# A change to a kernel

A Trainium2 kernel in raw Bass. Each change is traced through the code before it is run; then its result is given, and at the end why.

## The inputs

The reference program's inputs, by name, type and shape:

~~~text
x: float32 [2, 1024, 256]
ctx_1024: float32 [2, 64, 256]
mask_Bx1xSxS2_bk1: bool [2, 1, 1024, 64]
L0_attn_WQ: float32 [16, 16, 256]
L0_attn_WK: float32 [16, 16, 256]
L0_attn_WV: float32 [16, 16, 256]
L0_attn_WO: float32 [16, 256, 16]
L0_xattn_Wq: float32 [256, 256]
L0_xattn_bq: float32 [256]
L0_xattn_Wk: float32 [256, 256]
L0_xattn_bk: float32 [256]
L0_xattn_Wv: float32 [256, 256]
L0_xattn_bv: float32 [256]
L0_xattn_Wo: float32 [256, 256]
L0_xattn_bo: float32 [256]
L0_ffn_input_ids: int32 [2, 128]
L0_ffn_gate_w: float32 [16, 256]
L0_ffn_gate_b: float32 [16]
L0_ffn_w13: float32 [16, 256, 256]
L0_ffn_w2: float32 [16, 256, 128]
L0_ffn_w13_s: float32 [256, 256]
L0_ffn_w2_s: float32 [256, 128]
~~~

## The kernel

This version passes the check below. Parts that the changes do not touch are left out, as marked.

~~~python
from contextlib import ExitStack
import concourse.bass as bass
from concourse import mybir
F32 = mybir.dt.float32
F32R = mybir.dt.float32r
BF16 = mybir.dt.bfloat16
U8 = mybir.dt.uint8
I32 = mybir.dt.int32
U32 = mybir.dt.uint32
ALU = mybir.AluOpType
ACT = mybir.ActivationFunctionType
AX = mybir.AxisListType
P = 128
B, S, D, H, DH = 2, 1024, 256, 16, 16
KC = D // P
T = B * S
NT = T // P
TB = S // P
S2 = 64
E, TOPK, INTER = 16, 4, 128
XR = D + E + TOPK + 1
REGION = T + P
# ... lines 23 to 28 stand in the diff
SCALE = DH ** -0.5
NEG = -1e30
MASKED = -4e15
HG = 4
NG = B * H // HG
GB = H // HG
VW = DH + 1
HS = 32
SPLIT_Q = (0, 1, 2, 0, 1, 0)
SPLIT_K = (0, 0, 0, 1, 1, 2)
KR = len(SPLIT_Q) * DH
# ... lines 40 to 52 stand in the diff
        _w = min(CH, P * (_i + 1) - CH * _c)
        if _w > 0:
# ... lines 55 to 57 left out
B_JOBS = [(c, j, pr) for c in range(NC) for j in range((c + 1) * CH // P) for pr in range(2)]
# ... lines 59 to 93 left out
def vector_order(g):
# ... lines 95 to 97 left out
    m = out.index(("M", 0))
    early = [s for s in out[:m] if s[0] == "A2"]
# ... lines 100 to 107 stand in the diff
    for step in range(2 * NT + LAGS["I"]):
        for kind, lag in LAGS.items():
# ... lines 110 to 123 left out
        for kind, after, c in SHARED_STEPS:
# ... lines 125 to 130 left out
        for kind, b in (("U", s + 2), ("T", s + 4), ("H", s + 1), ("D", s)):
# ... lines 132 to 134 left out
def build(nc, a, out, qk_parts, l_dram, slots, sums_of, marks):
    with ExitStack() as ctx:
        def sb(name, shape, dt):
            return ctx.enter_context(nc.sbuf_tensor(name, shape, dt))
        def sem(name):
            return ctx.enter_context(nc.semaphore(name))
        def wait(eng, s, value):
            if not isinstance(value, int) or value > 0:
                eng.wait_ge(s, value)
# ... lines 144 to 149 left out
        xT = sb("x_T", [P, KC, T], F32)
# ... lines 151 to 158 left out
        vg_flat = vg[:].rearrange("p u t h v -> p (u t h v)")
# ... lines 160 to 166 stand in the diff
        temps = sb("temps", [P, 6144], F32)
# ... lines 168 to 173 left out
        on_mem = sb("o_norm", [P, NG * S], F32)
# ... lines 175 to 182 left out
        sg = ct[:, 0:1024].rearrange("p (u s) -> p u s", u=2)
# ... lines 184 to 196 stand in the diff
        w_mem = sb("w_o1_xqkv", [P, 2048], F32)
        wo1 = w_mem[:, 0:512].rearrange("p (c n) -> p c n", c=GB // 2)
        wxq, wxk, wxv = (w_mem[:, 512 * i:512 * i + 512].rearrange("p (c n) -> p c n", c=KC) for i in (1, 2, 3))
        used = [0]
# ... lines 201 to 206 stand in the diff
        bk = sb("b_k", [P, 2], F32)
        gw = sb("gate_w", [P, KC, E], F32)
# ... lines 209 to 211 left out
        identf = sb("ident_f", [P, P], F32)
# ... lines 213 to 229 left out
        biased_mem = over_w(NT * (E + TOPK))
# ... lines 231 to 235 left out
        comb = over_w(NT * E).rearrange("p (t e) -> p t e", t=NT)
        mpick = over_w(NT * E // 2).bitcast(BF16).rearrange("p (t e) -> p t e", t=NT)
        msum = over_w(NGR * E // 2).bitcast(BF16).rearrange("p (q e) -> p q e", q=NGR)
        mtile = over_w(E)
        vrow = over_w(GMAX * E).rearrange("p (t e) -> p t e", t=GMAX)
        rtop = over_w(NT * 8).rearrange("p (t e) -> p t e", t=NT)
        ridx = over_w(NT * TOPK).bitcast(I32).rearrange("p (t k) -> p t k", t=NT)
# ... lines 243 to 251 stand in the diff
        assert used[0] <= 2048
        brow = onehot[:, E:E + 1]
        ctmp = rtop.rearrange("p t e -> p (t e)")[:, 0:XB4 * E].rearrange("p (u e) -> p u e", u=XB4)
        later = rtop.rearrange("p t e -> p (t e)")[:, XB4 * E:XB4 * (E + TOPK)].rearrange("p (u k) -> p u k", u=XB4)
        place = rtop.rearrange("p t e -> p (t e)")[:, XB4 * (E + TOPK):XB4 * (E + TOPK + 1)]
        above = biased_mem[:, 0:E * E].rearrange("p (e i) -> p e i", e=E)
        tabrow = picked_mem[0:2, 0:P].bitcast(I32)
        ones = nmx[:].rearrange("p c h i -> p (c h i)").bitcast(BF16)
        slot_base = nm[:].rearrange("p u n -> p (u n)")[:, 0:2 * E].bitcast(BF16)
        earlier = causA
        assert stacks_at == vg_at + 4 * 3072 and temps_at == stacks_at + 4 * 20480
# ... lines 263 to 266 left out
        s13s = nc.alloc_sbuf_tensor_at("s13_split", [P, 2, KC * 2 * INTER], F32R, offset=temps_at + 4 * 4096)
# ... lines 268 to 271 left out
        xs_h = nc.alloc_sbuf_tensor_at("x_high", [P, KC, T], F32R, offset=on_at)
        xs_l = nc.alloc_sbuf_tensor_at("x_low", [P, KC, T], F32R, offset=xT_at)
# ... lines 274 to 278 left out
        ps = ctx.enter_context(nc.psum_tensor("ps", [P, 8, CH], F32))
# ... lines 280 to 294 left out
        l_spread = [sem(f"l_spread{u}") for u in range(2)]
        b_ready, b_exp, pv_done, o_kept, l_moved, l_recip, o_done, vg_ready = (
            sem(n) for n in ("b_ready", "b_exp", "pv_done", "o_kept", "l_moved", "l_recip", "o_done", "vg_ready"))
        y_ready, ln_in, ln_chain, ln_pow, ln_done, xT_ready, xT_kept = (
            sem(n) for n in ("y_ready", "ln_in", "ln_chain", "ln_pow", "ln_done", "xT_ready", "xT_kept"))
        kv_ready, kv_kept, mask_ready, xq_ready, xq_kept = (
            sem(n) for n in ("kv_ready", "kv_kept", "mask_ready", "xq_ready", "xq_kept"))
        xs_ready, xs_max, xs_sub, xp_exp, xpT_ready, xpT_kept, xo_recip, xo_norm, xoT_ready = (
# ... lines 303 to 309 stand in the diff
        scattered = [sem(f"scattered{q}") for q in range(NGR)]
        tab_out, tab_in, rows_in, padded = (sem(n) for n in ("tab_out", "tab_in", "rows_in", "padded"))
        ln_shift = sem("ln_shift")
        w_hi, w_lo, xs_hi, xs_lo, h_hi, h_lo = (sem(n) for n in ("w_hi", "w_lo", "xs_hi", "xs_lo", "h_hi", "h_lo"))
        g_ready, g_silu, h_done, moe_y, y_added = (
            sem(n) for n in ("g_ready", "g_silu", "h_done", "moe_y", "y_added"))
        xb_in = [sem(f"block_in{u}") for u in range(XB)]
        xb_T, xb_hi, xb_lo, gu_ready, gu_silu, hb_done, hb_T, hb_hi, hb_lo, yb_ready, c_ready = (
# ... lines 318 to 324 stand in the diff
        V_BANKS = (6, 7, 6, 7, 6, 2, 3, 4)
        QK = [(b, o, t) for b in range(B) for o in range(2) for t in range(2)]
# ... lines 327 to 339 left out
        P1_DVE += [_tail[2]] + _tail[:2] + _tail[3:]
# ... lines 341 to 347 stand in the diff
            return (1, b // 4 + 1) if b % 4 == 3 else (0, b + 1 - (b + 1) // 4)
        KV_TILES = (5, 15)
# ... lines 350 to 358 left out
        def _(sp):
# ... lines 360 to 434 left out
            for i in range(4):
                some = slice(4 * i, 4 * i + 4)
                sp.dma_start(w13r[:, some, 1], a["w13"][:, some]).then_inc(ld_we[i], 16)
                sp.dma_start(w2r[:, some, 1], a["w2"][:, some]).then_inc(ld_we[i], 16)
            sp.dma_start(consts, a["consts"]).then_inc(ld_const, 16)
# ... lines 440 to 443 left out
            sp.wait_ge(o_scaled, NG)
# ... lines 445 to 469 stand in the diff
                if b % XB4 == 0:
                    upto = min(b + XB4, NBK)
                    _, four = nc.values_load_multi_w_load_instructions(
                        tabrow[1:2, b:upto], engines=[mybir.EngineType.SP], min_val=0, max_val=ROWS - P,
# ... lines 474 to 481 stand in the diff
                                 sums_of[0:TOPK * T].rearrange("(k p j) d -> p k j d", k=TOPK, p=P)
# ... lines 483 to 488 left out
        def _(pool):
# ... lines 490 to 549 left out
            def w_low(e):
                pool.wait_ge(w_hi, 2 * e + 2)
                for raw, high, low in zip(raw_of(e), part_of(e, 0), part_of(e, 1)):
# ... lines 553 to 559 stand in the diff
                power(t)
# ... lines 561 to 565 left out
            for kind, n in XO:
# ... lines 567 to 577 left out
                if kind == "C":
                    q, t, k = n
                    if (t, k) == (FIRST[q], 0):
                        pool.wait_ge(r_index, q + 1)
                        pool.wait_ge(r_comb, q + 1)
                        pool.wait_ge(ln_done, NT + FIRST[q + 1])
                    pool.indirect_dma_start(
                        slots, bass.IndirectOffsetOnAxis(ridx[:, t, k:k + 1].bitcast(U32), 0),
                        xe[:, t, :], None).then_inc(scattered[q], 16)
            for b in range(NBK):
# ... lines 588 to 594 stand in the diff
                act.wait_ge(qk_ready, n + 1)
# ... lines 596 to 598 left out
                nc.scalar.activation(parts[:, n % 2, 0, :], src, ACT.Copy).then_inc(part_a, 1)
# ... lines 600 to 650 left out
            def shared(c):
                act.wait_ge(g_ready, c + 1)
                wait(act, h_done, c - 1)
                nc.scalar.activation(sg[:, c % 2, :], ps[:, c % 2, :], ACT.Silu).then_inc(g_silu, 1)
                act.wait_ge(h_done, c + 1)
                wait(act, moe_y, c - 1)
                if c == 0:
                    act.wait_ge(xo_ready, 2 * NT)
                if c == 1:
                    act.wait_ge(y_ready, 2 * NT)
                nc.scalar.activation(hs[c % 2][:, 0], hT[:, c % 2, :], ACT.Copy).then_inc(h_hi, 1)
            def x_high(c):
                act.wait_ge(xT_kept, NT + 4 * c + 4)
# ... lines 664 to 669 stand in the diff
                    if n >= 2:
# ... lines 671 to 690 left out
                if kind == "X":
                    act.wait_ge(xT_ready, NT + n + 1)
                    nc.scalar.activation(xT[:, :, P * n:P * n + P],
                                         ps[:, 7, 0:D].rearrange("p (c s) -> p c s", c=KC),
                                         ACT.Copy).then_inc(xT_kept, 1)
                if kind == "L":
                    act.wait_ge(r_logit, n + 1)
                    size = GROUPS[n]
                    nc.scalar.activation(score[:, FIRST[n]:FIRST[n + 1], :],
                                         ps[:, 7, D:D + size * E].rearrange("p (t e) -> p t e", t=size),
                                         ACT.Exp, scale=-1.0).then_inc(r_kept, 1)
                    for c in CHUNKS_OF[n]:
# ... lines 703 to 715 stand in the diff
                    if b >= 3:
                        act.wait_ge(gu_ready, b - 2)
                    else:
                        act.wait_ge(g_ready, 4)
                    nc.scalar.activation(xsp[b % 3][:, 0].rearrange("p k s -> p (k s)"), ps[:, b % 2, 0:D],
                                         ACT.Copy).then_inc(xb_hi, 1)
# ... lines 722 to 728 left out
                if kind == "H":
# ... lines 730 to 732 left out
                    else:
                        act.wait_ge(moe_y, 4)
                    nc.scalar.activation(hsp[:, b % 3, 0], ps[:, 4 + b % 2, 0:P], ACT.Copy).then_inc(hb_hi, 1)
# ... lines 736 to 744 stand in the diff
                wait(act, ln_shift, NT + c)
# ... lines 746 to 751 left out
        def _(dve):
# ... lines 753 to 756 left out
            def group(g, order):
                for kind, n in order:
                    if kind in ("A", "A2"):
# ... lines 760 to 764 left out
                        nc.vector.tensor_reduce(nmx[:, c, h0:h0 + nh, i],
                                                ps[:, A_BANKS[n % 3], 0:w * nh].rearrange("p (h k) -> p h k", h=nh),
                                                axis=AX.X, op=ALU.max, negate=True).then_inc(a_max, 1)
# ... lines 768 to 836 left out
            for t in range(NT + 1):
                if KV_TILES[0] <= t < KV_TILES[1]:
                    span = KV_TILES[1] - KV_TILES[0]
                    at = t - KV_TILES[0]
# ... lines 841 to 859 left out
            def link(instruction, n=1):
                instruction.then_inc(r_chain, 1)
                steps[0] += n
                dve.wait_ge(r_chain, steps[0])
            def norm_shift(n, slot):
# ... lines 865 to 870 stand in the diff
                    dve.wait_ge(filled, 12)
                dve.wait_ge(r_kept, q + 1)
# ... lines 873 to 909 left out
            def slot_rows(q):
# ... lines 911 to 914 left out
                link(nc.vector.tensor_tensor(vrow[:, 0:size], rank, mpick[:, tiles], ALU.mult))
# ... lines 916 to 948 stand in the diff
                dve.wait_ge(r_logit, GROUP_OF[c][-1] + 1)
                nc.vector.tensor_tensor(xs_l[:, :, CH * c:CH * c + CH], xT[:, :, CH * c:CH * c + CH],
                                        xs_h[:, :, CH * c:CH * c + CH], ALU.subtract).then_inc(xs_lo, 1)
            def shared(c):
                dve.wait_ge(g_silu, c + 1)
                wait(dve, h_hi, c - 1)
                wait(dve, h_lo, c - 1)
                nc.vector.tensor_tensor(hT[:, c % 2, :], ps[:, 2 + c % 2, :], sg[:, c % 2, :],
                                        ALU.mult).then_inc(h_done, 1)
                dve.wait_ge(h_hi, c + 1)
                wait(dve, moe_y, c - 1)
                nc.vector.tensor_tensor(hs[c % 2][:, 1], hT[:, c % 2, :], hs[c % 2][:, 0],
                                        ALU.subtract).then_inc(h_lo, 1)
            def add_shared(c):
                dve.wait_ge(moe_y, c + 1)
                for q in GROUP_OF[c]:
                    dve.wait_ge(scattered[q], 16 * TOPK * GROUPS[q])
                for i in range(4):
                    t = 4 * c + i
                    nc.vector.tensor_tensor(x[:, t, :], y_of(c, i), x[:, t, :], ALU.add).then_inc(y_added, 1)
            for kind, n in XO:
# ... lines 970 to 1002 left out
                if kind == "I":
# ... lines 1004 to 1022 stand in the diff
                at, blocks = XB4 * g % XB, slice(XB4 * g, XB4 * g + n)
                link(nc.vector.tensor_tensor(ctmp[:, 0:n], xblk[:, at:at + n, D:D + E], ohb[:, blocks, 0:E], ALU.mult))
                link(nc.vector.reduce_sum(cblk[:, blocks], ctmp[:, 0:n], axis=AX.X))
                link(nc.vector.tensor_tensor(later[:, 0:n], xblk[:, at:at + n, D + E:D + E + TOPK],
                                             own[:, blocks].unsqueeze(2).to_broadcast([P, n, TOPK]), ALU.is_gt))
# ... lines 1028 to 1035 stand in the diff
                    if b >= 3:
                        dve.wait_ge(gu_ready, b - 2)
                    nc.vector.tensor_tensor(xsp[b % 3][:, 1].rearrange("p k s -> p (k s)"), ps[:, b % 2, 0:D],
                                            xsp[b % 3][:, 0].rearrange("p k s -> p (k s)"),
# ... lines 1040 to 1045 stand in the diff
                        dve.wait_ge(hb_T, b - 2)
                    else:
                        dve.wait_ge(h_hi, 4)
                        dve.wait_ge(h_lo, 4)
                    nc.vector.tensor_tensor(hblk[:, b % 3, :], ps[:, 2 + b % 2, INTER:2 * INTER], gsil[:, b % 3, :],
                                            ALU.mult).then_inc(hb_done, 1)
                if kind == "H":
                    dve.wait_ge(hb_hi, b + 1)
                    nc.vector.tensor_tensor(hsp[:, b % 3, 1], ps[:, 4 + b % 2, 0:P], hsp[:, b % 3, 0],
                                            ALU.subtract).then_inc(hb_lo, 1)
# ... lines 1056 to 1064 stand in the diff
                dve.wait_ge(ld_acc[c], 32)
                dve.wait_ge(y_added, 4 * c + 4)
                nc.vector.tensor_tensor(x[:, tiles], x[:, tiles], accb[:, 0, tiles], ALU.add).then_inc(acc_in, 1)
# ... lines 1068 to 1104 left out
        def _(pe):
# ... lines 1106 to 1220 left out
            for t in range(NT + 4):
# ... lines 1222 to 1237 left out
                if s >= 0 and s % 4 == 3:
                    pe.wait_ge(xT_kept, s + 1)
                    for o in range(2):
                        if s >= 4:
                            pe.wait_ge(xq_kept, s // 4 * 2 + o - 1)
                        for k in range(KC):
# ... lines 1244 to 1261 stand in the diff
                    for n, (hp, wp) in enumerate(PASSES):
                        last = nc.tensor.matmul(y_of(c, i), hs[c % 2][:, hp, P * i:P * i + P], s2s[:, wp],
                                                start=(i % 2 == 0 and n == 0), stop=(n == 2),
                                                skip_group_check=True)
                last.then_inc(moe_y, 1)
            oT_turned, ranked = [0], [0]
            def ranks(q):
# ... lines 1269 to 1271 left out
                    pe.wait_ge(ld_const, 48)
# ... lines 1273 to 1278 stand in the diff
                for i in range(size - 1):
# ... lines 1280 to 1282 left out
                if q:
                    nc.tensor.matmul(rank, ones, msum[:, q - 1].unsqueeze(1).to_broadcast([P, size, E]),
# ... lines 1285 to 1291 stand in the diff
            pe.wait_ge(ln_in, NT)
            pe.wait_ge(xT_kept, NT)
            pe.wait_ge(kv_kept, 20)
# ... lines 1295 to 1297 left out
            for kind, n in XO:
# ... lines 1299 to 1314 left out
                if kind == "V":
# ... lines 1316 to 1319 left out
                    for r in range(4):
                        at = 2 * VW * (4 * o + r)
# ... lines 1322 to 1348 left out
                if kind == "L":
                    pe.wait_ge(xT_kept, NT + FIRST[n + 1])
                    pe.wait_ge(xT_kept, NT + tiles)
                    logits = n + 1
                    for t in range(FIRST[n], FIRST[n + 1]):
                        at = D + E * (t - FIRST[n])
                        for k in range(KC):
                            last = nc.tensor.matmul(ps[:, 7, at:at + E], xT[:, k, P * t:P * t + P],
# ... lines 1357 to 1374 stand in the diff
            for kind, b in BLOCKS:
                if kind == "T":
                    pe.wait_ge(xb_in[b % XB], 16 * (b // XB + 1))
# ... lines 1378 to 1388 stand in the diff
                            tabrow[0:1, b:upto], engines=[mybir.EngineType.PE], min_val=0, max_val=E - 1,
                            skip_runtime_bounds_check_because="clamped by VectorE")
                        expert.update(zip(range(b, upto), four))
                if kind == "U":
# ... lines 1393 to 1398 stand in the diff
                            last = nc.tensor.matmul(ps[:, 2 + b % 2, 0:D], xsp[b % 3][:, xp, k, :],
                                                    w13s[:, bass.ds(expert[b], 1), wp, at:at + 2 * INTER],
                                                    start=(k == 0 and n == 0), stop=(k == KC - 1 and n == 2))
                    last.then_inc(gu_ready, 1)
                if kind == "H":
                    pe.wait_ge(hb_done, b + 1)
                    if b >= 2:
# ... lines 1406 to 1411 stand in the diff
                    if b >= 2:
# ... lines 1413 to 1415 left out
                    else:
                        pe.wait_ge(xT_kept, 2 * NT)
                        pe.wait_ge(r_kept, NGR)
# ... lines 1419 to 1436 left out
def kernel(**inputs):
# ... lines 1438 to 1467 left out
    row, col = np.arange(P)[:, None], np.arange(P)[None, :]
# ... lines 1469 to 1473 left out
    base[0], base[1], base[2] = T * np.arange(E), P * np.arange(E), 1
    data["slot_base"] = base.reshape(P, 4 * E).astype(bf)
# ... lines 1476 to 1482 stand in the diff
    nc = bacc.Bacc("TRN2", target_bir_lowering=False, num_devices=1)
# ... lines 1484 to 1491 left out
    slots = nc.dram_tensor("expert_slots", (ROWS, XR), F32, kind="Internal").ap()
    sums_of = nc.dram_tensor("expert_outputs", (TOPK * T + (2 * E - 1) * P, D), F32, kind="Internal").ap()
    marks = nc.dram_tensor("block_marks", (NBK + 1, E + 1), F32, kind="Internal").ap()
# ... lines 1495 to 1498 left out
~~~

## The check

Each version is built for the chip and then run in the instruction-level simulator with its race detector on. The run must end, and the outputs must be finite and agree with the reference within bounds. A version can fail by a data race, a semaphore race, a deadlock, NaN or inf, wrong values, a read of memory that it has not written, or a refusal by the build. The simulator fills memory that was never written with NaN and refuses most reads of bytes that still belong to an earlier tile. The race detector takes semaphore waits and drains, with what follows from them, as order. Queue order serves between TensorE's matmuls and transposes, except in the row-tile case below; on another engine it does not order a compute instruction's write after an earlier compute instruction's read, whatever the distance. It also counts as data races, when nothing orders them, two engines on one PSUM bank and 32-partition quadrant, reads included; two matmuls from different row tiles of one tiling mode into one bank and quadrant; and two Pool instructions in which different Q7 cores both read or both write the same 16 partitions, the cores being counted from each operand's start partition. A wait on an engine's compute instruction covers its earlier compute instructions. Most reads of SBUF or PSUM bytes last written under another tensor's name are refused, padding included.

## Change 1, to the kernel above

~~~diff
--- before.py
+++ after.py
@@ -23,6 +23,7 @@
 ROWS = E * REGION + (E - 1) * P
 NBK = T * TOPK // P + E - 1
 XB, XB4 = 8, 4
+YB = 8
 PASSES = ((0, 0), (0, 1), (1, 0))
 ROUTE_SCALE = 2.5
 EPS = 1e-5
@@ -40,13 +41,16 @@
 KM = KR + 3
 CH = 512
 NC = S // CH
-GROUPS = (4, 4, 4, 2, 1, 1)
+GROUPS = (2, 4, 2, 2, 2, 2, 2)
 NGR = len(GROUPS)
 FIRST = [sum(GROUPS[:q]) for q in range(NGR + 1)]
 GMAX = max(GROUPS)
 CHUNKS_OF = [[c for c in range(T // CH) if FIRST[q] < 4 * c + 4 <= FIRST[q + 1]] for q in range(NGR)]
 GROUP_OF = [[q for q in range(NGR) if FIRST[q] < 4 * c + 4 and FIRST[q + 1] > 4 * c] for c in range(T // CH)]
 PIECES = 3
+EARLY = 5
+NB1 = 32
+assert -(-(FIRST[EARLY] * P * TOPK - E * (P - 1)) // P) >= NB1
 A_JOBS = []
 for _i in range(TB):
     for _c in range(NC):
@@ -100,8 +104,9 @@
     return [s for s in out[:m] if s[0] != "A2"] + [out[m]] + early + out[m + 1:]
 LAGS = {"S": 0, "T": 2, "V": 4, "N": 4, "P": 5, "O": 5, "Y": 6, "Z": 7, "X": 8, "L": 9, "R": 9, "M": 10, "Q": 10,
         "W": 11, "K": 12, "I": 12}
-SHARED_STEPS = (("G", 3, 0), ("G", 5, 1), ("E", 5, 0), ("E", 7, 1), ("D", 7, 0), ("A", 8, 0), ("G", 9, 2), ("D", 9, 1),
-                ("E", 10, 2), ("A", 10, 1), ("D", 11, 2), ("A", 12, 2))
+SHARED_STEPS = (("G", 3, 0), ("G", 4, 1), ("G", 4, 2), ("G", 5, 3), ("E", 5, 0), ("B", 5, 0), ("E", 6, 1), ("D", 6, 0),
+                ("U", 7, 0), ("D", 7, 1), ("A", 7, 0), ("A", 8, 1), ("G", 8, 4), ("G", 9, 5), ("E", 10, 2), ("G", 10, 6),
+                ("G", 10, 7), ("D", 11, 2), ("E", 11, 3), ("A", 11, 2))
 def x_order():
     out, waiting = [], []
     ends = {2 * FIRST[q + 1] - 1: q for q in range(NGR)}
@@ -160,7 +165,8 @@
         kbd = vg_flat[:, 0:2048].rearrange("p (o b h k) -> p o b h k", o=2, b=B, h=8)
         vbd = vg_flat[:, 2048:2048 + B * H * VW].rearrange("p (b r v) -> p b r v", b=B, r=8)
         xblk = vg_flat[:, 0:XB * XR].rearrange("p (u n) -> p u n", u=XB)
-        consts = vg_flat[:, 2730:2730 + 306]
+        consts = vg_flat[:, 2730:2730 + 306 + E]
+        c127 = vg_flat[:, 3036:3036 + E]
         c128, bcol, b128, erow = consts[:, 0:16], consts[:, 16:17], consts[:, 17:18], consts[:, 18:34]
         tri = consts[:, 34:290].rearrange("p (e f) -> p e f", e=E)
         numbers = consts[:, 290:306]
@@ -184,13 +190,13 @@
         hT = ct[:, 1024:2048].rearrange("p (u s) -> p u s", u=2)
         gsil = ct[:, 0:384].rearrange("p (u s) -> p u s", u=3)
         hblk = ct[:, 1024:1408].rearrange("p (u s) -> p u s", u=3)
-        yb = on_mem[:, 1024:2048].rearrange("p (u d) -> p u d", u=4)
-        marked = on_mem[:, 2560:2560 + (NBK + 1) * (E + 1)]
-        ohb = marked.rearrange("p (b e) -> p b e", e=E + 1)
+        yb = xT[:].rearrange("p c t -> p (c t)")[:, 0:YB * D].rearrange("p (u d) -> p u d", u=YB)
         wqkv_mem = sb("w_qkv", [P, KC * 3 * D], F32)
         wqkv = wqkv_mem[:, :].rearrange("p (c n) -> p c n", c=KC)
         bv = wqkv_mem[:, 0:D]
         bo = wqkv_mem[:, D:2 * D]
+        marked = wqkv_mem[:, 0:(NBK + 1) * (E + 1)]
+        ohb = marked.rearrange("p (b e) -> p b e", e=E + 1)
         mask_words = wqkv_mem[:, 2 * D:2 * D + NT * S2 // 4].bitcast(mybir.dt.uint32)
         mask8 = mask_words.bitcast(U8).rearrange("p (t k) -> p t k", t=NT)
         mask = wqkv_mem[:, 3 * D:3 * D + NT * S2 // 2].bitcast(BF16).rearrange("p (t k) -> p t k", t=NT)
@@ -201,6 +207,7 @@
         def over_w(words):
             used[0] += words
             return w_mem[:, used[0] - words:used[0]]
+        kept_y = [sb("shared_y", [P, 4, D], F32)[:], on_mem[:, 2560:3584].rearrange("p (t d) -> p t d", t=4)]
         wxo = sb("w_xo", [P, KC, D], F32)
         ctxT = sb("ctx_T", [P, KC, B, 2, S2], F32)
         bq = sb("b_q", [P, 2], F32)
@@ -243,9 +250,10 @@
         prow = over_w(E).bitcast(I32)
         nblk, endb, gcol, gend = over_w(E), over_w(E), over_w(E + 1), over_w(E)
         bexp, bfirst = over_w(1), over_w(1)
-        bcol_kept = over_w(1)
+        bcol_kept, bused = over_w(1), over_w(1)
         tabF = over_w(2)
         onehot = over_w(E + 1)
+        used_e = over_w(E)
         own = sb("own_row", [P, NBK + 1], F32)[:]
         cblk = over_w(NBK + 1)
         idxs = over_w(NBK + 1).bitcast(I32)
@@ -303,7 +311,7 @@
             sem(n) for n in ("xs_ready", "xs_max", "xs_sub", "xp_exp", "xpT_ready", "xpT_kept", "xo_recip", "xo_norm",
                              "xoT_ready"))
         xo_ready, xo_kept, bo_added = sem("xo_ready"), sem("xo_kept"), sem("bo_added")
-        r_kept = sem("r_kept")
+        r_kept, y_moved = sem("r_kept"), sem("y_moved")
         r_logit, r_chain = sem("r_logit"), sem("r_chain")
         r_comb, r_rank, r_index, r_ends, r_table, r_turned = (
             sem(n) for n in ("r_comb", "r_rank", "r_index", "r_ends", "r_table", "r_turned"))
@@ -318,7 +326,7 @@
             sem(n) for n in ("xb_T", "xb_hi", "xb_lo", "gu_ready", "gu_silu", "hb_done", "hb_T", "hb_hi", "hb_lo",
                              "yb_ready", "c_ready"))
         yb_kept = [sem(f"yb_kept{u}") for u in range(2)]
-        landed = [sem(f"landed{u}") for u in range(4)]
+        landed = [sem(f"landed{u}") for u in range(YB)]
         ld_acc = [sem(f"ld_acc{c}") for c in range(4)]
         acc_in, acc_sum, ln_root = sem("acc_in"), sem("acc_sum"), sem("ln_root")
         block = ctx.enter_context(nc.Block())
@@ -341,7 +349,7 @@
         XO = x_order()
         BLOCKS = block_steps()
         routed = []
-        PADS_SP = E // 2
+        PADS_AT, LATE_AT, TURN_AT, ADD_AT = 10, 27, 16, 40
         def y_of(c, i):
             return ps[:, c % 2 + 2 * (i // 2), D * (i % 2):D * (i % 2) + D]
         def kept_by(b):
@@ -445,25 +453,42 @@
             sp.dma_start(s13r[:, 1], a["w13"][:, SHARED]).then_inc(ld_ws, 16)
             sp.dma_start(s2r[:, 1], a["w2"][:, SHARED]).then_inc(ld_ws, 16)
             sp.dma_start(slots[E * REGION:ROWS, :], a["pad"][E * P:]).then_inc(padded, 16)
-            sp.wait_ge(r_ends, 1)
-            _, ends = nc.values_load_multi_w_load_instructions(
-                prow[0:1, 0:PADS_SP], engines=[mybir.EngineType.SP], min_val=0, max_val=E * REGION - P,
-                skip_runtime_bounds_check_because="clamped by VectorE")
-            for e in range(PADS_SP):
-                sp.dma_start(slots[bass.ds(ends[e], P), :], a["pad"][P * e:P * e + P]).then_inc(padded, 16)
             sp.wait_ge(r_table, 1)
-            sp.dma_start(marks, onehot[0:NBK + 1]).then_inc(tab_out, 16)
+            sp.dma_start(marks[0:NB1], onehot[0:NB1]).then_inc(tab_out, 16)
+            sp.wait_ge(kv_kept, 20)
+            sp.wait_ge(xs_ready, 2 * NT)
+            sp.wait_ge(bo_added, NT)
+            sp.wait_ge(tab_out, 16)
+            sp.dma_start(marked[:, 0:NB1 * (E + 1)], marks[0:NB1].rearrange("b e -> (b e)").unsqueeze(0)
+                         .to_broadcast([P, NB1 * (E + 1)])).then_inc(rows_in, 16)
             sp.wait_ge(tab_in, 1)
-            sp.wait_ge(padded, 16 * (E + 1))
-            for q in range(NGR):
+            sp.wait_ge(xo_ready, 2 * NT)
+            for q in range(EARLY):
                 sp.wait_ge(scattered[q], 16 * TOPK * GROUPS[q])
-            sp.wait_ge(xo_ready, 2 * NT)
+            ends = []
             for b in range(NBK):
-                if b == XB:
-                    sp.wait_ge(tab_out, 16)
-                    sp.wait_ge(g_ready, 4)
-                    sp.dma_start(marked, marks.rearrange("b e -> (b e)").unsqueeze(0)
-                                 .to_broadcast([P, (NBK + 1) * (E + 1)])).then_inc(rows_in, 16)
+                if b == PADS_AT:
+                    sp.wait_ge(r_ends, 1)
+                    for e in range(0, E, XB4):
+                        _, four = nc.values_load_multi_w_load_instructions(
+                            prow[0:1, e:e + XB4], engines=[mybir.EngineType.SP], min_val=0, max_val=E * REGION - P,
+                            skip_runtime_bounds_check_because="clamped by VectorE")
+                        ends += four
+                if 0 <= b - PADS_AT < E:
+                    e = b - PADS_AT
+                    sp.dma_start(slots[bass.ds(ends[e], P), :], a["pad"][P * e:P * e + P]).then_inc(padded, 16)
+                if b == LATE_AT:
+                    sp.wait_ge(r_table, 2)
+                    sp.dma_start(marks[NB1:NBK + 1], onehot[NB1:NBK + 1]).then_inc(tab_out, 16)
+                if b == LATE_AT + 2:
+                    sp.wait_ge(tab_out, 32)
+                    sp.dma_start(marked[:, NB1 * (E + 1):], marks[NB1:NBK + 1].rearrange("b e -> (b e)").unsqueeze(0)
+                                 .to_broadcast([P, (NBK + 1 - NB1) * (E + 1)])).then_inc(rows_in, 16)
+                if b == NB1:
+                    sp.wait_ge(tab_in, 2)
+                    sp.wait_ge(padded, 16 * (E + 1))
+                    for q in range(EARLY, NGR):
+                        sp.wait_ge(scattered[q], 16 * TOPK * GROUPS[q])
                 if b >= XB:
                     sp.wait_ge(xb_T, b - XB + 1)
                     sp.wait_ge(c_ready, (b - XB) // XB4 + 1)
@@ -474,8 +499,8 @@
                         skip_runtime_bounds_check_because="clamped by VectorE")
                 sp.dma_start(xblk[:, b % XB, :], slots[bass.ds(four[b % XB4], P), :]).then_inc(xb_in[b % XB], 16)
             sp.wait_ge(yb_ready, NBK)
-            for u in range(4):
-                sp.wait_ge(landed[u], 16 * len(range(u, NBK, 4)))
+            for u in range(YB):
+                sp.wait_ge(landed[u], 16 * len(range(u, NBK, YB)))
             for c in range(4):
                 for u in range(2):
                     sp.dma_start(accb[:, 2 * u:2 * u + 2, 4 * c:4 * c + 4, :],
@@ -553,7 +578,7 @@
                     nc.gpsimd.tensor_tensor(low, raw, high, ALU.subtract).then_inc(w_lo, 1)
             def x_low(c):
                 pool.wait_ge(xs_hi, c + 1)
-                pool.wait_ge(r_logit, c + 1)
+                pool.wait_ge(r_logit, GROUP_OF[c][-1] + 1)
                 nc.gpsimd.tensor_tensor(xs_l[:, :, CH * c:CH * c + CH], xT[:, :, CH * c:CH * c + CH],
                                         xs_h[:, :, CH * c:CH * c + CH], ALU.subtract).then_inc(xs_lo, 1)
             for t in range(NT):
@@ -588,7 +613,7 @@
                 u, kept = kept_by(b)
                 pool.wait_ge(yb_kept[u], kept)
                 pool.indirect_dma_start(sums_of, bass.IndirectOffsetOnAxis(idxs[:, b:b + 1].bitcast(U32), 0),
-                                        yb[:, b % 4, :], None).then_inc(landed[b % 4], 16)
+                                        yb[:, b % YB, :], None).then_inc(landed[b % YB], 16)
         @block.scalar
         def _(act):
             def part_a_of(n):
@@ -664,6 +689,11 @@
                 act.wait_ge(xs_ready, 2 * (4 * c + 4))
                 nc.scalar.activation(xs_h[:, :, CH * c:CH * c + CH], xT[:, :, CH * c:CH * c + CH],
                                      ACT.Copy).then_inc(xs_hi, 1)
+            def move_y(c):
+                act.wait_ge(moe_y, c + 1)
+                for u in range(2):
+                    nc.scalar.activation(kept_y[c - 2][:, 2 * u:2 * u + 2].rearrange("p t d -> p (t d)"),
+                                         ps[:, c % 2 + 2 * u, :], ACT.Copy).then_inc(y_moved, 1)
             for kind, n in XO:
                 if kind == "S":
                     act.wait_ge(xs_sub, n + 1)
@@ -703,13 +733,9 @@
                         x_high(c)
                 if kind == "E":
                     shared(n)
-            act.wait_ge(r_ends, 1)
-            _, ends = nc.values_load_multi_w_load_instructions(
-                prow[0:1, PADS_SP:E], engines=[mybir.EngineType.Activation], min_val=0, max_val=E * REGION - P,
-                skip_runtime_bounds_check_because="clamped by VectorE")
-            for e in range(PADS_SP, E):
-                act.dma_start(slots[bass.ds(ends[e - PADS_SP], P), :], a["pad"][P * e:P * e + P]).then_inc(padded, 16)
-            shared(3)
+                if kind == "A" and n >= 2:
+                    move_y(n)
+            move_y(3)
             for kind, b in BLOCKS:
                 if kind == "T":
                     act.wait_ge(xb_T, b + 1)
@@ -736,9 +762,9 @@
                 if kind == "D" and kept_by(b)[0] == 0:
                     act.wait_ge(yb_ready, b + 1)
                     act.wait_ge(c_ready, b // XB4 + 1)
-                    if b >= 4:
-                        act.wait_ge(landed[b % 4], 16 * (b // 4))
-                    nc.scalar.activation(yb[:, b % 4, :], ps[:, 6 + b % 2, 0:D], ACT.Identity,
+                    if b >= YB:
+                        act.wait_ge(landed[b % YB], 16 * (b // YB))
+                    nc.scalar.activation(yb[:, b % YB, :], ps[:, 6 + b % 2, 0:D], ACT.Identity,
                                          scale=cblk[:, b:b + 1]).then_inc(yb_kept[0], 1)
             for c in range(4):
                 act.wait_ge(ln_chain, 3 * LN3_BASE + 9 * c + 9)
@@ -865,6 +891,7 @@
                 dve.wait_ge(ln_pow, n + 1)
                 nc.vector.scalar_tensor_tensor(nmr[:, slot:slot + 1], mv[:, slot, 0:1], -1.0, rstd[:, slot:slot + 1],
                                                ALU.mult, ALU.mult).then_inc(ln_shift, 1)
+            total = mtile
             def route_scores(q):
                 tiles = slice(FIRST[q], FIRST[q + 1])
                 if q == 0:
@@ -916,33 +943,69 @@
                 for i in range(size - 1):
                     nc.vector.max(rtop[:, FIRST[q] + i, :], vrow[:, i, :]).then_inc(r_chain, 1)
                 link(nc.vector.max(rtop[:, end, :], vrow[:, size - 1, :]), size)
+                if q in (EARLY - 1, NGR - 1):
+                    link(nc.vector.tensor_copy(total, ps[:, 5, D + GMAX * E:D + (GMAX + 1) * E]))
                 if q == NGR - 1:
-                    link(nc.vector.tensor_copy(mtile, ps[:, 5, D + GMAX * E:D + (GMAX + 1) * E]))
-                    nc.vector.tensor_tensor(prow, mtile, erow, ALU.add).then_inc(r_ends, 1)
+                    nc.vector.tensor_tensor(prow, total, erow, ALU.add).then_inc(r_ends, 1)
                 link(nc.vector.tensor_scalar(slots_of[:, tiles], rtop[:, tiles, 0:TOPK], -1.0, None, ALU.add))
                 nc.vector.tensor_scalar(ridx[:, tiles, :], rtop[:, tiles, 0:TOPK], -1.0, None,
                                         ALU.add).then_inc(r_index, 1)
-            def block_table():
-                total = mtile
-                dve.wait_ge(r_index, NGR)
+            def count_blocks(limits):
                 link(nc.vector.tensor_tensor(above, total.unsqueeze(2).to_broadcast([P, E, E]),
-                                             c128.unsqueeze(1).to_broadcast([P, E, E]), ALU.is_gt))
+                                             limits.unsqueeze(1).to_broadcast([P, E, E]), ALU.is_gt))
                 link(nc.vector.reduce_sum(nblk, above, axis=AX.X))
+            def ends_of_blocks():
                 link(nc.vector.tensor_tensor(above, nblk.unsqueeze(1).to_broadcast([P, E, E]), tri, ALU.mult))
                 link(nc.vector.reduce_sum(endb, above, axis=AX.X))
+            def experts_of_blocks():
                 link(nc.vector.memset(gcol, 1.0))
                 link(nc.vector.tensor_scalar(gcol[:, 1:E + 1], endb, bcol, None, ALU.is_le))
+                link(nc.vector.tensor_tensor(onehot[:, 0:E], gcol[:, 0:E], gcol[:, 1:E + 1], ALU.subtract))
+                link(nc.vector.tensor_tensor(gend, gcol[:, 1:E + 1], endb, ALU.mult))
+            def rows_of_blocks():
                 link(nc.vector.reduce_sum(bexp, gcol[:, 1:E + 1], axis=AX.X))
-                link(nc.vector.tensor_tensor(gend, gcol[:, 1:E + 1], endb, ALU.mult))
                 link(nc.vector.reduce_max(bfirst, gend, axis=AX.X))
                 link(nc.vector.tensor_scalar(brow, bexp, float(REGION), b128, ALU.mult, ALU.add))
+            def early_table():
+                dve.wait_ge(r_index, EARLY)
+                count_blocks(c127)
+                ends_of_blocks()
+                link(nc.vector.tensor_tensor(gend, endb, nblk, ALU.subtract))
+                link(nc.vector.tensor_scalar(gend, gend, float(NB1), None, ALU.min))
+                link(nc.vector.scalar_tensor_tensor(used_e, endb, float(NB1), gend, ALU.min, ALU.subtract))
+                experts_of_blocks()
+                rows_of_blocks()
                 link(nc.vector.scalar_tensor_tensor(brow, bfirst, -float(P), brow, ALU.mult, ALU.add))
-                link(nc.vector.tensor_scalar(brow, brow, float(ROWS - P), None, ALU.min))
-                link(nc.vector.tensor_copy(tabF[:, 1:2], brow))
+                link(nc.vector.tensor_scalar(tabF[:, 1:2], brow, float(ROWS - P), None, ALU.min))
                 link(nc.vector.tensor_scalar(tabF[:, 0:1], bexp, float(E - 1), None, ALU.min))
-                link(nc.vector.tensor_tensor(onehot[:, 0:E], gcol[:, 0:E], gcol[:, 1:E + 1], ALU.subtract))
                 link(nc.vector.tensor_copy(bcol_kept, bcol))
                 nc.vector.memset(cblk, 0.0).then_inc(r_table, 1)
+            def late_table(part):
+                if part == 0:
+                    dve.wait_ge(r_index, NGR)
+                    count_blocks(c128)
+                if part == 1:
+                    link(nc.vector.tensor_tensor(nblk, nblk, used_e, ALU.subtract))
+                    ends_of_blocks()
+                if part == 2:
+                    dve.wait_ge(tab_out, 16)
+                    link(nc.vector.tensor_scalar(endb, endb, float(NB1), None, ALU.add))
+                    experts_of_blocks()
+                if part == 3:
+                    rows_of_blocks()
+                    link(nc.vector.tensor_scalar(bfirst, bfirst, float(NB1), None, ALU.max))
+                if part == 4:
+                    link(nc.vector.tensor_tensor(gend, onehot[:, 0:E], used_e, ALU.mult))
+                    link(nc.vector.reduce_sum(bused, gend, axis=AX.X))
+                    link(nc.vector.tensor_tensor(bused, bused, bfirst, ALU.subtract))
+                    link(nc.vector.scalar_tensor_tensor(brow, bused, float(P), brow, ALU.mult, ALU.add))
+                if part == 5:
+                    dve.wait_ge(r_turned, 1)
+                    link(nc.vector.tensor_scalar(tabF[:, 1:2], brow, float(ROWS - P), None, ALU.min))
+                    nc.vector.tensor_scalar(tabF[:, 0:1], bexp, float(E - 1), None, ALU.min).then_inc(r_table, 1)
+            def keep_table(blocks, turned, part):
+                dve.wait_ge(r_turned, part + 1)
+                nc.vector.tensor_copy(tabrow[:, blocks], turned[:, blocks]).then_inc(tab_in, 1)
             def x_low(c):
                 dve.wait_ge(xs_hi, c + 1)
                 dve.wait_ge(xs_lo, c)
@@ -1004,19 +1067,21 @@
                     slot_rows(n)
                 if kind == "M":
                     for c in CHUNKS_OF[n]:
-                        if c == 2:
+                        if c >= 2:
                             x_low(c)
                 if kind == "E":
                     shared(n)
-                if kind == "A":
+                if kind == "A" and n < 2:
                     add_shared(n)
-            block_table()
-            x_low(3)
-            dve.wait_ge(r_turned, 1)
-            nc.vector.tensor_copy(tabrow, ps[0:2, 5, 0:P]).then_inc(tab_in, 1)
-            shared(3)
-            add_shared(3)
+                if kind == "B":
+                    early_table()
+                if kind == "U":
+                    keep_table(slice(0, NB1), ps[0:2, 5, 0:P], 0)
             def block_weights(g):
+                if XB4 * g in (0, NB1):
+                    blocks = slice(0, NB1) if g == 0 else slice(NB1, NBK + 1)
+                    dve.wait_ge(rows_in, 16 if g == 0 else 32)
+                    link(nc.vector.tensor_scalar(own[:, blocks], ohb[:, blocks, E], bcol_kept, None, ALU.add))
                 n = min(XB4, NBK - XB4 * g)
                 for b in range(XB4 * g, XB4 * g + n):
                     dve.wait_ge(xb_in[b % XB], 16 * (b // XB + 1))
@@ -1028,8 +1093,11 @@
                 link(nc.vector.reduce_sum(place[:, 0:n], later[:, 0:n], axis=AX.X))
                 nc.vector.scalar_tensor_tensor(idxs[:, blocks], place[:, 0:n], float(T), xblk[:, at:at + n, XR - 1],
                                                ALU.mult, ALU.add).then_inc(c_ready, 1)
-            dve.wait_ge(rows_in, 16)
-            link(nc.vector.tensor_scalar(own, ohb[:, :, E], bcol_kept, None, ALU.add))
+            def add_kept(t):
+                q = max(q for q in range(NGR) if FIRST[q] <= t)
+                dve.wait_ge(scattered[q], 16 * TOPK * GROUPS[q])
+                dve.wait_ge(y_moved, (t - 8) // 2 + 1)
+                nc.vector.tensor_tensor(x[:, t, :], kept_y[t // 4 - 2][:, t % 4, :], x[:, t, :], ALU.add).then_inc(y_added, 1)
             for kind, b in BLOCKS:
                 if kind == "T":
                     dve.wait_ge(xb_hi, b + 1)
@@ -1040,6 +1108,12 @@
                                             ALU.subtract).then_inc(xb_lo, 1)
                     if b % XB4 == XB4 - 1 or b == NBK - 1:
                         block_weights(b // XB4)
+                    if 4 <= b < 10:
+                        late_table(b - 4)
+                    if b == TURN_AT:
+                        keep_table(slice(NB1, NBK), ps[0:2, b % 2, D:D + P], 1)
+                    if b >= ADD_AT and b % 4 == 1 and (b - ADD_AT) // 4 < 8:
+                        add_kept(8 + (b - ADD_AT) // 4)
                 if kind == "U":
                     dve.wait_ge(gu_silu, b + 1)
                     if b >= 3:
@@ -1056,9 +1130,9 @@
                 if kind == "D" and kept_by(b)[0] == 1:
                     dve.wait_ge(yb_ready, b + 1)
                     dve.wait_ge(c_ready, b // XB4 + 1)
-                    if b >= 4:
-                        dve.wait_ge(landed[b % 4], 16 * (b // 4))
-                    nc.vector.tensor_scalar(yb[:, b % 4, :], ps[:, 7, 0:D], cblk[:, b:b + 1], None,
+                    if b >= YB:
+                        dve.wait_ge(landed[b % YB], 16 * (b // YB))
+                    nc.vector.tensor_scalar(yb[:, b % YB, :], ps[:, 7, 0:D], cblk[:, b:b + 1], None,
                                             ALU.mult).then_inc(yb_kept[1], 1)
             def add_blocks(c):
                 tiles = slice(4 * c, 4 * c + 4)
@@ -1244,18 +1318,23 @@
                             last = nc.tensor.matmul(ps[:, 6 + o, :], wxq[:, k, P * o:P * o + P],
                                                     xT[:, k, P * (s - 3):P * (s + 1)], start=(k == 0), stop=(k == KC - 1))
                         last.then_inc(xq_ready, 1)
-            def project(c):
-                wait(pe, y_added, 4 * (c - 1))
+            def project(c, part):
+                if c < 2 and part == 0:
+                    pe.wait_ge(xs_sub, 2 * NT - 1 + c)
+                if c < 2 and part == 1:
+                    pe.wait_ge(xpT_kept, 2 * NT - 1 + c)
+                if c >= 2:
+                    pe.wait_ge(y_added, 4 * (c - 1))
                 pe.wait_ge(w_lo, 2 * E + 2)
                 pe.wait_ge(xs_lo, c + 1)
-                for part in range(2):
-                    for k in range(KC):
-                        for n, (wp, xp) in enumerate(PASSES):
-                            at = 2 * INTER * k + P * part
-                            last = nc.tensor.matmul(ps[:, 2 * part + c % 2, :], s13s[:, wp, at:at + P],
-                                                    (xs_l if xp else xs_h)[:, k, CH * c:CH * c + CH],
-                                                    start=(k == 0 and n == 0), stop=(k == KC - 1 and n == 2))
-                last.then_inc(g_ready, 1)
+                for k in range(KC):
+                    for n, (wp, xp) in enumerate(PASSES):
+                        at = 2 * INTER * k + P * part
+                        last = nc.tensor.matmul(ps[:, 2 * part + c % 2, :], s13s[:, wp, at:at + P],
+                                                (xs_l if xp else xs_h)[:, k, CH * c:CH * c + CH],
+                                                start=(k == 0 and n == 0), stop=(k == KC - 1 and n == 2))
+                if part:
+                    last.then_inc(g_ready, 1)
             def down(c):
                 pe.wait_ge(h_lo, c + 1)
                 for i in range(4):
@@ -1273,6 +1352,8 @@
                 else:
                     pe.wait_ge(r_index, q)
                 pe.wait_ge(xo_kept, oT_turned[0])
+                if q >= EARLY:
+                    pe.wait_ge(tab_in, 1)
                 size, first = GROUPS[q], FIRST[q]
                 rank = ps[:, 5, D:D + size * E].rearrange("p (t e) -> p t e", t=size)
                 nc.tensor.matmul(rank, earlier[:], mpick[:, first:first + size], start=True, stop=False)
@@ -1285,7 +1366,7 @@
                                      start=False, stop=False)
                 last = nc.tensor.matmul(rank, ones, slot_base[:, 0:size * E].rearrange("p (t e) -> p t e", t=size),
                                         start=False, stop=True)
-                if q == NGR - 1:
+                if q in (EARLY - 1, NGR - 1):
                     last = nc.tensor.matmul(ps[:, 5, D + GMAX * E:D + (GMAX + 1) * E], ones, msum[:, q], start=True,
                                             stop=True)
                 last.then_inc(r_rank, 1)
@@ -1357,18 +1438,16 @@
                                                     gw[:, k, :], start=(k == 0), stop=(k == KC - 1))
                     last.then_inc(r_logit, 1)
                 if kind == "G":
-                    if n < 2:
-                        pe.wait_ge(xs_sub, 2 * NT)
-                        pe.wait_ge(xpT_kept, 2 * NT - 1 + n)
-                    project(n)
+                    project(n // 2, n % 2)
+                if kind == "U":
+                    pe.wait_ge(r_table, 1)
+                    pe.wait_ge(xo_kept, oT_turned[0])
+                    pe.wait_ge(r_index, ranked[0])
+                    nc.tensor.transpose(ps[0:2, 5, 0:P], tabF, identf[:]).then_inc(r_turned, 1)
                 if kind == "D":
                     down(n)
                 if kind == "K":
                     ranks(n)
-            pe.wait_ge(r_table, 1)
-            pe.wait_ge(r_index, NGR)
-            nc.tensor.transpose(ps[0:2, 5, 0:P], tabF, identf[:]).then_inc(r_turned, 1)
-            project(3)
             down(3)
             expert = {}
             pe.wait_ge(tab_in, 1)
@@ -1378,11 +1457,16 @@
                     if b >= 2:
                         pe.wait_ge(xb_lo, b - 1)
                     else:
-                        pe.wait_ge(y_added, 12 + 4 * b)
+                        pe.wait_ge(y_moved, 2 * b + 1)
+                    if b in (NB1, TURN_AT + 2):
+                        pe.wait_ge(tab_in, 2)
                     for k in range(KC):
                         last = nc.tensor.transpose(ps[:, b % 2, P * k:P * k + P], xblk[:, b % XB, P * k:P * k + P],
                                                    identf[:])
                     last.then_inc(xb_T, 1)
+                    if b == TURN_AT:
+                        pe.wait_ge(r_table, 2)
+                        nc.tensor.transpose(ps[0:2, b % 2, D:D + P], tabF, identf[:]).then_inc(r_turned, 1)
                     if b % XB4 == 0:
                         upto = min(b + XB4, NBK)
                         _, four = nc.values_load_multi_w_load_instructions(
@@ -1393,6 +1477,8 @@
                     pe.wait_ge(xb_lo, b + 1)
                     if b >= 2:
                         pe.wait_ge(hb_done, b - 1)
+                    else:
+                        pe.wait_ge(y_moved, 2 * b + 2)
                     for k in range(KC):
                         for n, (wp, xp) in enumerate(PASSES):
                             at = 2 * INTER * k
@@ -1406,6 +1492,8 @@
                         pe.wait_ge(hb_lo, b - 1)
                     elif b == 0:
                         pe.wait_ge(xo_norm, NT)
+                    else:
+                        pe.wait_ge(r_index, NGR)
                     nc.tensor.transpose(ps[:, 4 + b % 2, 0:P], hblk[:, b % 3, :], identf[:]).then_inc(hb_T, 1)
                 if kind == "D":
                     pe.wait_ge(hb_lo, b + 1)
@@ -1476,7 +1564,8 @@
     lower = (np.arange(E)[None, :] <= np.arange(E)[:, None]).reshape(-1)
     data["consts"] = np.concatenate([np.broadcast_to(P * np.arange(E), (P, E)), row, P * row,
                                      np.broadcast_to(REGION * np.arange(E), (P, E)),
-                                     np.broadcast_to(lower, (P, E * E)), NT * row + np.arange(NT)[None, :]], axis=1).astype(np.float32)
+                                     np.broadcast_to(lower, (P, E * E)), NT * row + np.arange(NT)[None, :],
+                                     np.broadcast_to(P * np.arange(E) + P - 1, (P, E))], axis=1).astype(np.float32)
     data["pad"] = np.concatenate([np.zeros(((2 * E - 1) * P, XR - 1)),
                                   TOPK * T + np.arange((2 * E - 1) * P)[:, None]], axis=1).astype(np.float32)
     data["hm"] = (row // DH == np.arange(8)[None, :]).astype(np.float32)
~~~

### Trace

1. Hunks in order.
- New constants: YB=8, GROUPS (2,4,2,2,2,2,2), EARLY=5, NB1=32 and an assert.
- SHARED_STEPS: G is split in two parts, B (early table) and U (turn) are new.
- `consts` gains 16 words and `c127`. `yb` moves to `xT` with 8 slots, and `marked` moves to `w_qkv`.
- `kept_y`, `bused` and `used_e` are new buffers; `y_moved` is a new semaphore; `landed` has 8 semaphores.
- SP: marks go out and come back in two halves. Pads are issued at b=10..25, the late table at 27/29, late waits at 32.
- Pool: a new `x_low` wait and `yb` slot. ACT: `move_y` is added, and the pads and shared(3) leave the tail.
- DVE: early_table, late_table parts at b=4..9, keep_table at U and b=16, add_kept at 41, 45 and so on.
- PE: project is split, a turn goes to bank 5, a second turn goes to `ps[0:2, b % 2, D:D + P]` at b=16, and waits change.
- Host: 16 more constant columns.

2. Counts. GROUPS sums to 16, NGR=7, FIRST=[0,2,6,8,10,12,14,16]. FIRST[5]=12, so (12·128·4 − 16·127)/128 = 4112/128, ceiling 33 ≥ 32. The assert holds. NBK = 64+15 = 79. In the early table `total > 128i+127` counts whole blocks, so at least 33 full blocks exist and the first 32 hold only rows from the first five groups. The constants end at 3036+16 = 3052 words, inside the 3072 of vg, and `xblk` ends at 8·277 = 2216, below 2730.

3. Does the late arithmetic agree? `used_e = min(endb,32) − min(endb−nblk,32)` sums to 32. Late nblk is the ceiling minus used_e, endb gains 32, and bfirst is at least 32. brow = REGION·e + 128p + 128(used − bfirst). For block 32 with a partly used expert this gives row 128·used inside that region, as needed. The clamp is now only on tabF. Since at least 64 blocks are used, p−bfirst ≤ 14 for p ≤ 78, so the unclamped marks stay equal to the clamped ones. The values agree.

4. New homes. `marked` takes 80·17 = 1360 of 1536 words. The first DMA writes 0:544 (bv, bo, part of mask_words) after kv_kept 20, xs_ready 32 and bo_added 16; the second writes 544:1360 at b=29, long after the masks' use. `yb` covers words 0:2048 of `xT`, which are xs_l[:,0]. The first write waits yb_ready 1, and the PE issues that matmul after project(3), whose matmuls are earlier TensorE instructions, so xs_l has been read. `yb` is written and read under the name of xT. kept_y[1], on_mem 2560:3584, lies over xs_h; move_y(3) waits moe_y 4, again behind project(3). Whether a left-out alias also uses these bytes is not printed.

5. Early scratch: `above` is biased_mem 0:256, and `total` is mtile. Could group 5's scores be live when B runs? The placing of B and lines 873 to 909 are left out, so this stays open and carries no verdict.

6. Handover of banks 0 to 3 into the blocks. move_y(2) frees bank 0 (y_moved 1) and bank 2 (2), move_y(3) frees bank 1 (3) and bank 3 (4). T0 waits 2·0+1, T1 waits 3, U0 waits 2, U1 waits 4. Each matches its bank. H1 into bank 5 waits r_index 7, after the last rank reads. These close.

7. Waits for a cycle. DVE part 2 at b=6 waits tab_out 16, given by SP's first marks DMA. Part 5 at b=9 waits r_turned 1 and gives r_table 2. PE at T16 waits r_table 2, then gives r_turned 2; DVE at b=16 waits that and gives tab_in 2. PE needs tab_in 2 at T18 and T32, and SP needs it at b=32. SP at 27 needs r_table 2, at 29 tab_out 32; DVE at b=35 needs rows_in 32. No loop appears. onehot is rewritten only after tab_out 16, so the first marks DMA has read it. `landed`: at b=8 the wait is 16·1 on slot 0, one earlier scatter, which is right.

8. The second turn. b=16, so b%2=0. PE order at T16: two transposes into ps[:,0,0:256], the last with `.then_inc(xb_T, 1)` giving 17; then `pe.wait_ge(r_table, 2)`; then `nc.tensor.transpose(ps[0:2, b % 2, D:D + P], tabF, identf[:])`, a write to bank 0, partitions 0 and 1, quadrant 0. Who else touches bank 0 there? ACT waits `act.wait_ge(xb_T, b + 1)` = 17 and gu_ready 14, then reads `ps[:, b % 2, 0:D]`, which is bank 0 on all four quadrants. The increment sits on the transpose before the turn, so it covers that one and its predecessors, not the turn.

9. Could another edge order the pair of step 8? For turn before read, ACT would need r_turned 2 or something PE does after the turn; gu_ready 14 is U13, already issued, and no printed ACT line waits on r_turned. For read before turn, PE would need xb_hi 17; the only wait between is r_table 2, which DVE gave at b=9. Neither exists. The columns differ (0:256 against 256:384), but the Trainium skill's PSUM page states that a TensorE write and a ScalarE read collide on the same bank and quadrant even at disjoint columns.

10. The same turn against DVE: `dve.wait_ge(xb_hi, b + 1)` and then a read of ps[:,0,0:D] for xsp low. xb_hi 17 follows from ACT's read, not from the turn, and keep_table waits r_turned 2 only afterwards. So that read is unordered with the turn as well. The T18 wait on tab_in 2 protects only the later overwrite of bank 0.

11. Compare the first turn into bank 5: PE waits xo_kept for all turned tiles and r_index for all ranked groups before it, and ranks(q≥5) waits tab_in 1. Bank 5 is guarded both ways, as far as these lines show, which bank 0 at b=16 is not.

12. Remaining places. add_kept at b=41..69 waits scattered and y_moved up to 4. SP reads early blocks from `slots` while groups 5 and 6 may still scatter; the rows are disjoint by step 2, though a range-wide view of the scatter could object. The shared_y growth is 4 KiB, and the total cannot be formed from the printed lines.

13. Weighing. The unguarded transpose into bank 0 at b=16 faces ACT's and DVE's reads of the same bank and quadrant with no semaphore edge either way, on every schedule. Nothing found earlier hangs or is refused, and the arithmetic looks right. The forecast is a PSUM bank conflict reported as a data race.

Verdict before the run: it fails with a data race (chance of passing: 6 in 100).

### Result

The version produced NaN or inf.

~~~text
NonfiniteError: expert_slots has 35456 nan elements, 100%
~~~

## Trying a fix

The message names `expert_slots` with 35456 NaN elements, 100%: 128 rows of XR = 277 words, one whole block read. At b = 8 SP loads `four` from `tabrow` for blocks 8 to 11. At b = PADS_AT = 10 the added loop over `prow` also binds `four`, and leaves it with the ends of experts 12 to 15. The block read of b = 10 then uses `four[2]`, the end of expert 14, where nothing was scattered and whose pad is issued only at b = 24. The repair must keep the block rows through the pad loads, so the pad loop gets its own name; a reload of `tabrow` would be extra work. PE keeps its values in `expert`, so it has no such slip. Separately, steps 8 to 10 hold, so the second turn moves before the transposes that raise `xb_T`.

~~~diff
--- before.py
+++ after.py
@@ -471,8 +471,8 @@
                     sp.wait_ge(r_ends, 1)
                     for e in range(0, E, XB4):
-                        _, four = nc.values_load_multi_w_load_instructions(
+                        _, pad_rows = nc.values_load_multi_w_load_instructions(
                             prow[0:1, e:e + XB4], engines=[mybir.EngineType.SP], min_val=0, max_val=E * REGION - P,
                             skip_runtime_bounds_check_because="clamped by VectorE")
-                        ends += four
+                        ends += pad_rows
                 if 0 <= b - PADS_AT < E:
                     e = b - PADS_AT
@@ -1461,11 +1461,11 @@
                     if b in (NB1, TURN_AT + 2):
                         pe.wait_ge(tab_in, 2)
+                    if b == TURN_AT:
+                        pe.wait_ge(r_table, 2)
+                        nc.tensor.transpose(ps[0:2, b % 2, D:D + P], tabF, identf[:]).then_inc(r_turned, 1)
                     for k in range(KC):
                         last = nc.tensor.transpose(ps[:, b % 2, P * k:P * k + P], xblk[:, b % XB, P * k:P * k + P],
                                                    identf[:])
                     last.then_inc(xb_T, 1)
-                    if b == TURN_AT:
-                        pe.wait_ge(r_table, 2)
-                        nc.tensor.transpose(ps[0:2, b % 2, D:D + P], tabF, identf[:]).then_inc(r_turned, 1)
                     if b % XB4 == 0:
                         upto = min(b + XB4, NBK)
~~~

Blocks 10 and 11 again use rows from `tabrow`, so they read scattered rows. With the turn first, `xb_T` 17 covers it, `xb_lo` 15 clears bank 0 before it, and `tab_in` 2 still guards the overwrite at T18. `r_table` 2 comes from DVE at b = 9, so no cycle arises. Open risks are the early scratch over `biased_mem` and `mtile`, the registers that `ends` holds, and early block reads beside late scatters. A pass is somewhat more likely than not. Chance of passing: 62 in 100.

The patched version gave wrong values.

~~~text
output 0 (2, 1024, 256): relative error 1.078e-01 (under 2e-2 is asked for); farthest at (1, 554, 172): 1.4975863695144653 for -0.9907594323158264
~~~

### A second try, on top of the first

The NaN is gone and no race is reported, so the first fault was cured and a hidden one shows. The farthest value, (1, 554), is token 1024 + 554 = 1578, in tile 12, the first tile of group 5 (FIRST[5] = 12). Step 5 left this place open. For q = 5, R falls at step 27 + 9 = 36. B most likely falls at step 36 too, behind R. There `early_table` writes `above`, words 0:256 of `biased_mem`. At 16 or 20 words a tile, tile 12 starts at word 192 or 240, so its scores are likely overwritten before its experts are picked. Formerly the table came after every group. The repair needs 256 words that no group uses: words 1280:1536 of `wqkv_mem`, behind `mask`. Moving B instead would rest on left-out uses of `biased_mem` and `mtile`.

~~~diff
--- before.py
+++ after.py
@@ -263,5 +263,5 @@
         later = rtop.rearrange("p t e -> p (t e)")[:, XB4 * E:XB4 * (E + TOPK)].rearrange("p (u k) -> p u k", u=XB4)
         place = rtop.rearrange("p t e -> p (t e)")[:, XB4 * (E + TOPK):XB4 * (E + TOPK + 1)]
-        above = biased_mem[:, 0:E * E].rearrange("p (e i) -> p e i", e=E)
+        above = wqkv_mem[:, 5 * D:5 * D + E * E].rearrange("p (e i) -> p e i", e=E)
         tabrow = picked_mem[0:2, 0:P].bitcast(I32)
         ones = nmx[:].rearrange("p c h i -> p (c h i)").bitcast(BF16)
~~~

`wqkv_mem` has 1536 words; `mask` ends at 1280 and the first marks DMA at 544, so both tables' scratch meets neither. The second marks DMA covers 1280:1360, but it waits `tab_out` 32 and `r_table` 2, which follow the last read of `above`. No space is added. The risks are a left-out reader of those weight words that is not ordered before DVE, or that the wrong values come from `kept_y` of tiles 12 to 15 instead. Tile 12 fits the scratch better. Chance of passing: 80 in 100.

The patched version passed the check.

The pass confirms that the new home of `above` cures the wrong values, though the patched version was not run on a chip. It does not show which of group 5's steps was still reading `biased_mem`; B's step and the tile layout were guessed from left-out lines. No run tested the moved turn alone. It makes block 16's transposes wait for `r_table` 2 and the turn; nothing else of the change is given up.

## Why change 1 failed

For the first fault the deciding rule is plain Python rebinding, in the code: a loop value lasts only until the next statement that binds its name. Before the change the pads stood outside the block loop and bound `ends`, so `four` was safe. A chip would be harmed too: blocks 10 and 11 would process the wrong rows.

For the second, the rule is that words of one tensor shared by two values serve both only if the last read of one precedes the first write of the other. That the accesses are ordered is not enough: `early_table` can write its scratch in perfect order between the write and the last read of a group's value, and still destroy that value. Before the change `block_table` waited for `r_index` NGR, so every group had finished with `biased_mem`. A chip would lose the same values, since the program itself overwrites them.

The trace in hindsight. Step 7 went through SP's loop for semaphores only, and step 12 took each early load from `slots` to read its own block's rows, which is false at b=10 and b=11. Step 1 noted "Pads are issued at b=10..25", but no step asked which `four` the load at b=10 uses. Running that trip by hand shows it: 10 % 4 is 2, so nothing refills the name.

Step 5 asked the right question about `above` and left it open, yet step 13 held that "the arithmetic looks right". Sound arithmetic in the table says nothing about the scores under its scratch. A table moved ahead of the last two groups made that overlap worth counting in the forecast.

The bank conflict of steps 8 to 10 stands by the code and the Trainium skill's PSUM page, though no run reported it. In the patched version the turn precedes the transpose that raises `xb_T`, so ACT's read follows it, and DVE's does after `xb_hi`.

To carry over. When a block of code is moved into a loop or to an earlier point, list every name it binds and every buffer it writes. Run by hand the trip where it fires, and ask of each name and buffer whether an older value is still to be read.
